# A change to a kernel

A Trainium2 kernel in raw Bass. Each change is traced through the code before it is run; then its result is given, and at the end why.

## The inputs

From the reference program:

~~~python
kernel_name = 'mk_hybrid_d1_jaxref_r8_67dea5'
~~~

The reference program's inputs, by name, type and shape:

~~~text
L0_attn_a_x: float32 [8, 512, 128]
L0_attn_a_Wi: float32 [128, 512]
L0_attn_a_bi: float32 [512]
L0_attn_a_Wx: float32 [256, 384]
L0_attn_a_bx: float32 [384]
L0_attn_a_Wdt: float32 [64, 256]
L0_attn_a_bdt: float32 [256]
L0_attn_a_A_log: float32 [256, 64]
L0_attn_a_Dp: float32 [256]
L0_attn_a_Wo: float32 [256, 128]
L0_attn_a_bo: float32 [128]
L0_attn_a_gamma: float32 [128]
L0_attn_a_beta: float32 [128]
L0_attn_b_Lambda_re: float32 [64]
L0_attn_b_Lambda_im: float32 [64]
L0_attn_b_B: float32 [64, 128, 2]
L0_attn_b_C: float32 [128, 64, 2]
L0_attn_b_D: float32 [128]
L0_attn_b_log_step: float32 [64, 1]
L0_ffn_Wg: float32 [128, 8]
L0_ffn_W1: float32 [8, 128, 256]
L0_ffn_W2: float32 [8, 128, 256]
L0_ffn_W3: float32 [8, 256, 128]
~~~

## The kernel

This version passes the check below. Parts that the changes do not touch are left out, as marked.

~~~python
from contextlib import ExitStack
import concourse.bass as bass
from concourse import mybir
ALU = mybir.AluOpType
ACT = mybir.ActivationFunctionType
F32 = mybir.dt.float32
BF16 = mybir.dt.bfloat16
I32 = mybir.dt.int32
AX_X = mybir.AxisListType.X
NB, L, D = 8, 512, 128
DI, NS = 256, 64
E, HID = 8, 256
TT = L // 128
PAIRS = DI // 2
HALF = PAIRS // 2
QUADS, PER_QUAD = 4, 16
EPS = 1e-5
LOWEST = -1e30
DUOS, DUO_HALF = PAIRS // 2, PAIRS // 4
D_RING, W_RING, H_RING = 2, 5, 6
CHUNKS, PER_CHUNK, B_RING = 8, 4, 2
PER_LOAD = PAIRS // CHUNKS
SUM_AT = 6
WEIGH_LAG, SUM_LAG = 3, 6
ACT_LAG, SILU_LAG, AQ_LAG = 3, 3, 2
PI = 3.141592653589793
MOE_AT = {1: 28, 2: 105}
QUARTER_SLOTS = 11
GATED_STEPS, OUTPUT_STEPS = (2, 3, 7, 8), (9, 13)
FIRST_LATE_TILE, FIRST_LATE_OUTPUT = 8, 3
LATE_OUTPUTS = {3: 0, 4: 7, 5: 14, 6: 18, 7: 23}
IN_THREE = ((1, 1), (1, 2), (1, 3), (2, 1), (2, 3))
TWO_BANKS = ("HGHG", "HGHG")
THREE_BANKS = ("HGYH", "GHGH")
THREE_STEPS = (2, 4, 7, 8)
def silu_at(m, j):
    return MOE_AT[m] + QUARTER_SLOTS * (j // 4)
def is_late_tile(m, j):
    return m == 2 and j >= FIRST_LATE_TILE
def is_late_output(m, e):
    return m == 2 and e >= FIRST_LATE_OUTPUT
def tile_slot(m, j, step=0):
    at = silu_at(m, j) + step
    return max(0, at - PAIRS) if is_late_tile(m, j) else at
def in_three(m, j):
    return (m, j // 4) in IN_THREE
def bank_of(m, j, gated):
    return (THREE_BANKS if in_three(m, j) else TWO_BANKS)[gated][j % 4]
def gated_step(m, j):
    return (THREE_STEPS if in_three(m, j) else GATED_STEPS)[j % 4]
def behind_third(m, e):
    return e % 2 == 1 and in_three(m, 2 * e + 2)
def output_slot(m, e):
    if is_late_output(m, e):
        return LATE_OUTPUTS[e]
    return silu_at(m, 2 * e) + OUTPUT_STEPS[e % 2] + (1 if behind_third(m, e) else 0)
def weigh_slot(m, e, n):
    at = output_slot(m, e) + WEIGH_LAG
    if behind_third(m, e):
        return at + 1 + n
    return at + 1 if e % 2 == 0 and in_three(m, 2 * e + 4) else at + n
S5_AT = output_slot(1, E - 1) + SUM_LAG - 3
GATES_AT, RES_AT = 44, 54
PRE_AT = 70
SETUP_ROWS_AT = PRE_AT + 9
SETUP_AT = PRE_AT + 10
MATRICES_AT = PRE_AT + 11
TURN_AT = PRE_AT + 18
SCALE_AT = 52
LN_AT = [PRE_AT - 6, 7, 16, S5_AT, MOE_AT[2] - 8]
RSTD_LAG, NORM_LAG = 6, 6
ROUTE = 14
FIRST_LOADS, PROJECTION_LOADS, LATE_LOADS, EXPERT_LOADS = 6, 13, 12, 3
GAP_STEP = 7
KINDS = ("late", "post", "pre")
DECAYS, GATES = "natural_log_exp_and_others", "silu_and_others"
PE_STEPS = [
    (5, "post", "Y", "z"), (MOE_AT[1] - 2, "post", "Y", "x1T"), (MOE_AT[1], "post", "Y", "lg1"),
    (S5_AT + 6, "post", "Y", "uT"), (S5_AT + 8, "post", "H", "P1"), (S5_AT + 8, "post", "Y", "P2"),
    (S5_AT + 15, "post", "H", "s5"), (S5_AT + 18, "post", "Y", "s5t"),
    (MOE_AT[2] - 2, "post", "Y", "x3T"), (MOE_AT[2], "post", "Y", "lg2"),
] + [(PRE_AT + _n, "pre", _b, _name) for _n, _b, _name in (
    (0, "H", "xnT"), (2, "G", "in0"), (3, "H", "in1"), (7, "G", "in2"), (8, "H", "in3"), (11, "G", "stepsB"),
    (13, "G", "C0"), (15, "H", "C1"), (16, "G", "dt0"), (24, "H", "dt1"))]
for _m in MOE_AT:
    for _j in range(2 * E):
        _kind = "late" if is_late_tile(_m, _j) else "post"
        PE_STEPS.append((tile_slot(_m, _j), _kind, bank_of(_m, _j, False), f"h{_m}_{_j}"))
        PE_STEPS.append((tile_slot(_m, _j, gated_step(_m, _j)), _kind, bank_of(_m, _j, True), f"g{_m}_{_j}"))
    for _e in range(E):
        PE_STEPS.append((output_slot(_m, _e), "late" if is_late_output(_m, _e) else "post", "Y", f"y{_m}_{_e}"))
PE_STEPS.sort(key=lambda s: (s[0], KINDS.index(s[1])))
SLOT = {name: slot for slot, _, _, name in PE_STEPS}
FIRST_SLOT = dict(SLOT, stepsB=PRE_AT + 6, dt0=PRE_AT + 8, dt1=PRE_AT + 9, in2=PRE_AT + 16, in3=PRE_AT + 17, C0=PRE_AT + 20, C1=PRE_AT + 21)
BANK = {name: bank for _, _, bank, name in PE_STEPS}
def tiles_in(m, late):
    return [j for j in range(2 * E) if is_late_tile(m, j) == late]
def outputs_in(m, late):
    return [e for e in range(E) if is_late_output(m, e) == late]
def tile_of(k):
    return k // HALF, (k % HALF) // QUADS, k % QUADS
def moe_pe(m, late):
    return sorted(([] if late else [(MOE_AT[m], "lg", 0)]) + [(SLOT[f"h{m}_{j}"], "h", j) for j in tiles_in(m, late)]
                  + [(SLOT[f"g{m}_{j}"], "g", j) for j in tiles_in(m, late)]
                  + [(SLOT[f"y{m}_{e}"], "y", e) for e in outputs_in(m, late)], key=lambda s: s[0])
def moe_v(m, late):
    return [(SLOT[f"g{m}_{j}"] + AQ_LAG, j) for j in tiles_in(m, late)]
def moe_act(m, late):
    return sorted([(SLOT[f"h{m}_{j}"] + SILU_LAG, "h", j) for j in tiles_in(m, late)]
                  + ([] if late else [(MOE_AT[m] + GAP_STEP, "gap", 0)])
                  + [(weigh_slot(m, e, n), "y", 2 * e + n) for e in outputs_in(m, late) for n in range(2)],
                  key=lambda s: s[0])
class Turn:
    def __init__(self, b, pre, post, late, pres, posts, lates):
        self.b, self.on, self.done = b, {"pre": pre, "post": post, "late": late}, {"pre": pres, "post": posts, "late": lates}
        self.pre, self.post, self.late = pre, post, late
    def begin(self, bank):
        kinds = [s[1] for s in PE_STEPS if s[2] == bank]
        return 1 + sum((self.done[kind] * kinds.count(kind) for kind in KINDS[1:]), self.done["late"] * kinds.count("late"))
    def before(self, name):
        bank = BANK[name]
        steps = sorted(PE_STEPS, key=lambda s: self.slot(s[3])) if self.b < 0 else PE_STEPS
        return self.begin(bank) + [s[3] for s in steps if s[2] == bank and self.on[s[1]]].index(name)
    def slot(self, name):
        return (FIRST_SLOT if self.b < 0 else SLOT)[name]
def both(one, other):
    left = [[next(g), g] for g in (one, other)]
    while left:
        first = min(left, key=lambda n: n[0])
        yield first[0]
        first[0] = next(first[1], None)
        left = [n for n in left if n[0] is not None]
def known(n, below):
    return isinstance(n, int) and n < below
def weave(pair, tasks):
    todo = [[t, next(t, None)] for t in tasks]
    for slot in range(PAIRS if pair else 0):
        pair(slot)
        for t in todo:
            while t[1] is not None and t[1] <= slot:
                t[1] = next(t[0], None)
    while any(t[1] is not None for t in todo):
        t = min((t for t in todo if t[1] is not None), key=lambda t: t[1])
        t[1] = next(t[0], None)
def hybrid_kernel(nc, x, Wi, bi, Wx, bx, Wdt, bdt, A_log, Dp, Wo, bo, gamma, beta, Lre, Lim, SB, SC, SD, log_step,
                  Wg, W1, W2, W3, c_ident, c_sel, c_wsum, c_rev, u_rows, out):
    d_rows = nc.dram_tensor("d_rows", (NB, DI, L), F32, kind="Internal").ap()
    b_rows = nc.dram_tensor("b_rows", (NB, NS, L), F32, kind="Internal").ap()
    with ExitStack() as ctx:
        def sb(name, shape, dt=F32):
            return ctx.enter_context(nc.sbuf_tensor(name, shape, dt))
        def sem(name):
            return ctx.enter_context(nc.semaphore(name))
# ... lines 154 to 159 left out
        hbi = sb("hbi", [128, 4]); bis = sb("bis", [128, 4]); bxs = sb("bxs", [128, 1]); bxc = sb("bxc", [128, 2])
        bdts = sb("bdts", [128, 2]); dps_ = sb("dps_", [128, 2]); bcs = sb("bcs", [128, 3, D])
        one_col = sb("one_col", [128, 1]); mhalf = sb("mhalf", [128, TT]); minus = sb("minus", [128, TT]); eps = sb("eps", [128, TT])
        al = sb("al", [128, 2 * QUADS, PER_QUAD]); nega = al
        s5p = sb("s5p", [128, 3]); s5w = sb("s5w", [128, 32]); s5i = sb("s5i", [128, 1], I32)
        mb = sb("mb", [128, 2, 128]); mc = sb("mc", [128, 2, 128])
        cosT = sb("cosT", [128, L]); sinT = sb("sinT", [128, L]); rT = sb("rT", [128, L]); sdt = sb("sdt", [128, 1])
        xnew = sb("xnew", [128, TT, D]); xn = sb("xn", [128, TT, D]); xnT = sb("xnT", [128, L])
        th = sb("th", [128, 2, L]); vh = sb("vh", [128, 2, L]); spa, du, dl = th, th, vh
        xs = sb("xs", [128, 2, L]); sres = sb("sres", [128, 2, L])
        steps_and_b = sb("steps_and_b", [128, L]); cm = sb("cm", [128, 2, L])
        dr = sb("dr", [128, 2, QUADS, L]); ur = sb("ur", [128, 2, QUADS, L]); br = sb("br", [128, B_RING, PER_CHUNK, L])
        cg = sb("cg", [128, 2, L]); xd = sb("xd", [128, 2, L]); resa = sb("resa", [128, TT, D])
        w = sb("w", [128, W_RING, 2, L]); h = sb("h", [128, H_RING, 2, L])
        y3 = sb("y3", [128, 2, L])
        z = sb("z", [128, TT, D]); x1 = sb("x1", [128, TT, D]); x2 = sb("x2", [128, TT, D]); nrm = sb("nrm", [128, TT, D]); nT = sb("nT", [128, L])
        bst = sb("bst", [128, 5, TT, 6]); bag = sb("bag", [128, 5, TT, 2]); var = sb("var", [128, 5, TT]); rs = sb("rs", [128, 5, TT]); nm = sb("nm", [128, 5, TT])
        yk = sb("yk", [128, TT, D]); rt = sb("rt", [128, 6, TT, E]); rc = sb("rc", [128, 4, TT])
        tq = sb("tq", [128, 2, L]); sq = sb("sq", [128, 2, L]); aq = sb("aq", [128, 4, L])
        rows, ones1 = aq[0:1, 0, 0:3 * D].rearrange("a (n c) -> a n c", n=3), aq[0:1, 1, 0:128]
        sbt, sct = z[0:NS, 0:2, :].rearrange("p a c -> p (a c)").rearrange("p (h j) -> p h j", j=2), z[:, 2, :].rearrange("p (n j) -> p n j", j=2)
        bb, cc = nrm[0:NS, :, :], x1[:, 0:2, :].rearrange("p j (c n) -> p j c n", c=2)
        zt = [tq[:, 0, :], tq[:, 1, :], sq[:, 0, :], sq[:, 1, :]]
        yT = zt[2]
        banks = {n: ctx.enter_context(nc.psum_tensor("bank" + n, [128, 512], F32)) for n in "HGY"}
        da = [ctx.enter_context(nc.psum_tensor(f"da{j}", [128, 2, 512], F32)) for j in range(D_RING)]
        ys = ctx.enter_context(nc.psum_tensor("ys", [128, 512], F32))
        filled = {n: sem("filled" + n) for n in "HGY"}
        drained = {n: sem("drained" + n) for n in "HGY"}
        first_loads = sem("first_loads"); loads = sem("loads"); late_loads = sem("late_loads"); expert_loads = sem("expert_loads"); halved = sem("halved"); x_in = sem("x_in"); residual_in = sem("residual_in"); x_out = sem("x_out")
        ones_ready = sem("ones_ready"); angles_ready = sem("angles_ready"); rates_ready = sem("rates_ready"); matrices_ready = sem("matrices_ready")
        setup_done = sem("setup_done"); outputs_scaled = sem("outputs_scaled"); setup_chain = sem("setup_chain"); rows_spread = sem("rows_spread")
        matrices_turned = sem("matrices_turned"); setup_a = sem("setup_a"); diagonal_a = sem("diagonal_a")
        steps_stored = [sem("steps_stored0"), sem("steps_stored1")]; inputs_stored = [sem("inputs_stored0"), sem("inputs_stored1")]; b_stored = sem("b_stored")
        delta_in = [sem("delta_in0"), sem("delta_in1")]; input_in = [sem("input_in0"), sem("input_in1")]
        b_in = [sem(f"b_in{c}") for c in range(B_RING)]
        decay_ready = sem("decay_ready"); product_ready = sem("product_ready")
        scanned = sem("scanned"); summed = sem("summed"); ys_taken = sem("ys_taken")
        gate_ready = sem("gate_ready"); skip_ready = sem("skip_ready"); direct_ready = sem("direct_ready"); c_ready = sem("c_ready"); res_ready = sem("res_ready")
        stats_ready = [sem(f"stats_ready{k}") for k in range(5)]; moments_ready = [sem(f"moments_ready{k}") for k in range(5)]
        rstd_ready = [sem(f"rstd_ready{k}") for k in range(5)]; normed = [sem(f"normed{k}") for k in range(5)]
        tanh_ready = sem("tanh_ready"); biased_ready = sem("biased_ready"); abs_ready = sem("abs_ready"); relu_ready = sem("relu_ready"); exp_ready = sem("exp_ready"); log_ready = sem("log_ready")
        inputs_ready = sem("inputs_ready")
        scaled_ready = sem("scaled_ready"); x1_ready = sem("x1_ready"); shifted_ready = sem("shifted_ready")
        gap_ready = sem("gap_ready"); gap_tanh_ready = sem("gap_tanh_ready"); routed = sem("routed")
        weighted = sem("weighted"); added = sem("added")
        sin_ready = sem("sin_ready"); turned_ready = sem("turned_ready"); diagonal_scanned = sem("diagonal_scanned"); real_ready = sem("real_ready")
        block = ctx.enter_context(nc.Block())
        def turns(pre_a, scan, post, late, first=()):
            weave(None, [pre_a(Turn(-1, True, False, False, 0, 0, 0))] + list(first))
            scan(Turn(0, True, False, False, 1, 0, 0))
            scan(Turn(1, True, True, False, 2, 0, 0))
            for b in range(2, NB - 1):
                scan(Turn(b, True, True, True, b + 1, b - 1, b - 2))
            scan(Turn(NB - 1, False, True, True, NB, NB - 2, NB - 3))
            t = Turn(NB, False, True, True, NB, NB - 1, NB - 2)
            weave(None, [late(t), post(t)])
            weave(None, [late(Turn(NB + 1, False, False, True, NB, NB, NB - 1))])
        def tasks_of(t, pre_a, post, late):
            return ([late(t)] if t.late else []) + ([post(t)] if t.post else []) + ([pre_a(t)] if t.pre else [])
        @block.sync
        def _(sp):
            def load(signal, dst, src):
                sp.dma_start(dst, src).then_inc(signal, 16)
            load(x_in, xnew[:, :, :], x[0].rearrange("(a p) c -> p a c", p=128))
            load(first_loads, ident[:, :], c_ident)
            load(first_loads, wi[:, :], Wi)
            load(loads, wx[:, :, :], Wx.rearrange("(k p) n -> p k n", p=128))
            load(loads, wdt[:, :], Wdt)
            load(loads, al[:, :, :], A_log.rearrange("(g i) (j n) -> i j g n", i=32, j=QUADS))
            for n, v in enumerate((bo, gamma, beta)):
                load(loads, rows[:, n, :], v.rearrange("(a n) -> a n", a=1))
            for j in range(2):
                for n, v in enumerate((Lre.rearrange("(p a) -> p a", a=1), Lim.rearrange("(p a) -> p a", a=1), log_step)):
                    load(late_loads, s5p[64 * j:64 * j + 64, n:n + 1], v)
# ... lines 235 to 240 left out
            def store_b(t):
                i = t.b + 1
                sp.wait_ge(drained[BANK["stepsB"]], t.before("stepsB") + 1)
                sp.dma_start(b_rows[i], steps_and_b[NS:2 * NS, :]).then_inc(b_stored, 16)
            def rows_of(rows_, i, half):
                return rows_[i, 128 * half:128 * half + 128, :]
            def store_steps(t, half):
                i = t.b + 1
                sp.wait_ge(drained[BANK[f"dt{half}"]], t.before(f"dt{half}") + 1)
                sp.dma_start(rows_of(d_rows, i, half).rearrange("(i q) t -> q i t", q=QUADS), dl[:, half, :]).then_inc(steps_stored[half], 16)
            def store_inputs(t, half):
                i = t.b + 1
                sp.wait_ge(inputs_ready, 2 * i + half + 1)
                sp.dma_start(rows_of(u_rows, i, half).rearrange("(i q) t -> q i t", q=QUADS), du[:, half, :]).then_inc(inputs_stored[half], 16)
            def spread_rows(rows_, i, half, dst, landed):
                src = rows_of(rows_, i, half).rearrange("(i q) t -> i (q t)", q=QUADS)
                sp.dma_start(dst[:, half, :, :].rearrange("p q t -> p (q t)"), src.unsqueeze(1).to_broadcast([32, QUADS, QUADS * L])).then_inc(landed[half], 16)
            def load_steps(i, half):
                sp.wait_ge(steps_stored[half], 16 * i + 16)
                if not known(i, 1):
                    sp.wait_ge(decay_ready, PAIRS * (i - 1) + HALF * (half + 1))
                spread_rows(d_rows, i, half, dr, delta_in)
            def load_inputs(i, half):
                sp.wait_ge(inputs_stored[half], 16 * i + 16)
                if not known(i, 1):
                    sp.wait_ge(product_ready, DUOS * (i - 1) + DUO_HALF * (half + 1))
                spread_rows(u_rows, i, half, ur, input_in)
            def load_b(chunk):
                i, n0 = chunk // CHUNKS, chunk % CHUNKS * PER_CHUNK % PER_QUAD
                sp.wait_ge(b_stored, 16 * i + 16)
                if not known(chunk, B_RING):
                    sp.wait_ge(product_ready, PER_LOAD // 2 * (chunk - B_RING + 1))
                src = b_rows[i].rearrange("(j n) t -> j (n t)", j=QUADS)[:, n0 * L:(n0 + PER_CHUNK) * L]
                sp.dma_start(br[:, chunk % B_RING, :, :].rearrange("p n t -> p (n t)"),
                             src.unsqueeze(0).to_broadcast([32, QUADS, PER_CHUNK * L])).then_inc(b_in[chunk % B_RING], 16)
# ... lines 276 to 304 left out
            def post(t):
                c = t.b - 1
                yield 0
                if not known(c, 1):
                    sp.wait_ge(moments_ready[4], 4 * c)
                sp.dma_start(x1[:, :, :], x[c].rearrange("(a p) c -> p a c", p=128)).then_inc(residual_in, 16)
            def late(t):
                c = t.b - 2
                yield SLOT["y2_7"] + 8
                sp.wait_ge(added, 2 * E * (c + 1))
                sp.dma_start(out[c].rearrange("(a p) c -> p a c", p=128), x2[:, :, :]).then_inc(x_out, 16)
            def scan(t):
                def pair(k):
                    if k % PER_LOAD == 0 and not (k == 0 and known(t.b, 1)) and (t.pre or k < PAIRS - PER_LOAD):
                        load_b(CHUNKS * t.b + k // PER_LOAD + 1)
                    if k == 0 and not known(t.b, 1):
                        load_steps(t.b, 1)
                        load_inputs(t.b, 1)
                weave(pair, tasks_of(t, pre_a, post, late))
# ... lines 324 to 326 left out
        def _(pe):
            def claim(t, name):
                pe.wait_ge(drained[BANK[name]], t.before(name))
                return banks[BANK[name]]
            def is_filled(t, name, ins):
                ins.then_inc(filled[BANK[name]], 1)
            def turn_tiles(t, name, src):
                p = claim(t, name)
                for a in range(TT):
                    ins = nc.tensor.transpose(p[:, a * 128:(a + 1) * 128], src(a), ident[:, :])
                is_filled(t, name, ins)
# ... lines 338 to 340 left out
            def setup():
                yield SETUP_ROWS_AT
                pe.wait_ge(loads, 16 * PROJECTION_LOADS)
                pe.wait_ge(ones_ready, 1)
                nc.tensor.matmul(ys[:, 0:3 * D], ones1, rows[:, :, :].rearrange("a n c -> a (n c)"),
                                 start=True, stop=True).then_inc(rows_spread, 1)
            def diagonal_setup():
                yield MATRICES_AT
                pe.wait_ge(late_loads, 16 * LATE_LOADS)
                pe.wait_ge(matrices_ready, 1)
                for j in range(4):
                    nc.tensor.transpose(banks["Y"][:, j * 64:(j + 1) * 64], bb[:, j, :], ident[0:64, 0:64])
                for j in range(2):
                    ins = nc.tensor.transpose(banks["Y"][:, 256 + j * 128:256 + (j + 1) * 128], cc[:, j, :, :].rearrange("h c p -> h (c p)"), ident[:, :])
                ins.then_inc(matrices_turned, 1)
            def pre_a(t):
# ... lines 357 to 360 left out
                def inputs(ms):
                    for m in ms:
                        yield t.slot(f"in{m}")
                        p = claim(t, f"in{m}")
                        if m == 0:
                            pe.wait_ge(drained[BANK["xnT"]], t.before("xnT") + 1)
                        is_filled(t, f"in{m}", nc.tensor.matmul(p[:, :], wi[:, m * 128:(m + 1) * 128], xnT[:, :],
                                                                start=True, stop=True))
                def project(name, lhs):
                    p = claim(t, name)
                    if name == "stepsB":
                        for m in range(2):
                            pe.wait_ge(drained[BANK[f"in{m}"]], t.before(f"in{m}") + 1)
                    for k in range(2):
                        ins = nc.tensor.matmul(p[:, :], lhs(k), xs[:, k, :], start=(k == 0), stop=(k == 1))
                    is_filled(t, name, ins)
                def steps():
                    for m in range(2):
                        yield t.slot(f"dt{m}")
                        p = claim(t, f"dt{m}")
                        if m == 0:
                            pe.wait_ge(drained[BANK["stepsB"]], t.before("stepsB") + 1)
                        is_filled(t, f"dt{m}", nc.tensor.matmul(p[:, :], wdt[:, m * 128:(m + 1) * 128], steps_and_b[0:NS, :],
                                                                start=True, stop=True))
                def gates():
                    for m in range(2):
                        yield t.slot(f"C{m}")
                        project(f"C{m}", lambda k: wx[:, k, 2 * NS + 128 * m:2 * NS + 128 * m + 128])
                def steps_b():
                    yield t.slot("stepsB")
                    project("stepsB", lambda k: wx[:, k, 0:2 * NS])
# ... lines 392 to 402 left out
            def moe(t, m, is_late):
# ... lines 404 to 411 left out
                for slot, name, n in moe_pe(m, is_late):
# ... lines 413 to 423 left out
                    else:
# ... lines 425 to 428 left out
                        else:
                            pe.wait_ge(drained[gated], t.before(f"g{m}_{2 * n + 1}") + 1)
                        if n == 0:
                            pe.wait_ge(outputs_scaled, QUADS)
# ... lines 433 to 437 left out
            def post(t):
# ... lines 439 to 457 left out
                for k, name in enumerate(("P1", "P2")):
                    p = claim(t, name)
                    if k == 0:
                        pe.wait_ge(drained[BANK["uT"]], t.before("uT") + 1)
                    is_filled(t, name, nc.tensor.matmul(p[:, :], mb[:, k, :], nT[:, :], start=True, stop=True))
                yield SLOT["s5"]
                p = claim(t, "s5")
                pe.wait_ge(real_ready, c + 1)
                nc.tensor.matmul(p[:, :], mc[:, 0, :], zt[0], start=True, stop=False)
                pe.wait_ge(drained[BANK["P2"]], t.before("P2") + 1)
                is_filled(t, "s5", nc.tensor.matmul(p[:, :], mc[:, 1, :], zt[1], start=False, stop=True))
                yield SLOT["s5t"]
                pe.wait_ge(drained[BANK["s5"]], t.before("s5") + 1)
                turn_tiles(t, "s5t", lambda a: yT[:, a * 128:(a + 1) * 128])
                yield from moe(t, 2, False)
            def late(t):
                yield from moe(t, 2, True)
            def scan(t):
                def sum_states(group):
                    n, half = group % PER_QUAD, group // PER_QUAD
                    pe.wait_ge(scanned, PAIRS * t.b + 4 * group + 4)
                    if n == 0:
                        if known(32 * t.b + group, 1):
                            pe.wait_ge(setup_done, 1)
                        else:
                            pe.wait_ge(ys_taken, 2 * t.b + half)
                    for q in range(QUADS):
                        ins = nc.tensor.matmul(ys[32 * q:32 * q + 32, :], wsum[:, :], h[:, (DUOS * t.b + 2 * group + q // 2) % H_RING, q % 2, :],
                                               start=(n == 0), stop=(n == PER_QUAD - 1))
                    ins.then_inc(summed, 1)
                def pair(k):
                    if k % 4 == SUM_AT % 4 and k >= SUM_AT:
                        sum_states((k - SUM_AT) // 4)
                def tail():
                    yield PAIRS
                    for group in range((PAIRS - 1 - SUM_AT) // 4 + 1, PAIRS // 4):
                        sum_states(group)
# ... lines 495 to 497 left out
        def _(act):
            A = nc.scalar.activation
            def got(t, name):
                act.wait_ge(filled[BANK[name]], t.before(name) + 1)
                return banks[BANK[name]]
            def copy_out(t, name, dst, src=None, func=ACT.Copy, **kw):
                p = got(t, name)
                A(dst, p[:, :] if src is None else src(p), func, **kw).then_inc(drained[BANK[name]], 1)
            def load_columns(signal, dst, src, at, n):
                for m in range(n):
                    act.dma_start(dst[:, m:m + 1], src[at + 128 * m:at + 128 * (m + 1)].rearrange("(p a) -> p a", a=1)).then_inc(signal, 16)
            load_columns(first_loads, bis, bi, 0, 4)
            load_columns(loads, bxs, bx, 0, 1)
# ... lines 511 to 514 left out
            def setup():
                yield PRE_AT + 4
                act.wait_ge(loads, 16 * PROJECTION_LOADS)
                A(al[:, :, :], al[:, :, :], ACT.Exp).then_inc(setup_a, 1)
            def diagonal_setup():
                yield PRE_AT + 4
                act.wait_ge(late_loads, 16 * LATE_LOADS)
                A(s5w[:, 0:1], s5p[:, 2:3], ACT.Exp).then_inc(diagonal_a, 1)
                act.wait_ge(rates_ready, 1)
                A(s5w[:, 3:4], s5w[:, 2:3], ACT.Exp).then_inc(diagonal_a, 1)
                yield SLOT["in1"] + ACT_LAG + 1
                act.wait_ge(angles_ready, 1)
                A(s5w[:, 6:7], s5w[:, 4:5], ACT.Sin).then_inc(diagonal_a, 1)
                A(s5w[:, 7:8], s5w[:, 5:6], ACT.Sin).then_inc(diagonal_a, 1)
                act.preload_act_table_set(DECAYS)
            def normalize(k, i, at, src, dst):
                yield at + NORM_LAG + (2 if k == 2 else 0)
                act.wait_ge(rstd_ready[k], 4 * i + 4)
                for a in range(TT):
                    A(dst[:, a, :], src[:, a, :], ACT.Identity, bias=nm[:, k, a:a + 1], scale=rs[:, k, a:a + 1]).then_inc(normed[k], 1)
            def pre_a(t):
                i = t.b + 1
                yield from normalize(0, i, LN_AT[0], xnew, xn)
                yield SLOT["xnT"] + ACT_LAG
                copy_out(t, "xnT", xnT[:, :])
                def silus(ms):
                    for m in ms:
                        yield t.slot(f"in{m}") + ACT_LAG
                        if m % 2 == 0:
                            act.preload_act_table_set(GATES)
                        p = got(t, f"in{m}")
                        if m == 0:
                            act.wait_ge(first_loads, 16 * FIRST_LOADS)
                        dst = xs[:, m, :] if m < 2 else sres[:, m - 2, :]
                        A(dst, p[:, :], ACT.Silu, bias=bis[:, m:m + 1]).then_inc(drained[BANK[f"in{m}"]], 1)
                def tanhs():
                    for m in range(4):
                        yield SLOT[f"in{m}"] + ACT_LAG
                        p = got(t, f"in{m}")
                        if m == 0 and known(i, 2):
                            act.wait_ge(halved, 1)
                        if m >= 2:
                            act.wait_ge(drained[BANK[f"in{m - 2}"]], t.before(f"in{m - 2}") + 1)
                        else:
                            act.wait_ge(steps_stored[m], 16 * i)
                            act.wait_ge(inputs_stored[m], 16 * i)
                        A(th[:, m % 2, :], p[:, :], ACT.Tanh, bias=hbi[:, m:m + 1], scale=0.5).then_inc(tanh_ready, 1)
                        A(p[:, :], p[:, :], ACT.Identity, bias=hbi[:, m:m + 1], scale=0.5).then_inc(biased_ready, 1)
                def steps_b():
                    yield t.slot("stepsB") + ACT_LAG
                    if not known(i, 1):
                        act.wait_ge(b_stored, 16 * i)
                    copy_out(t, "stepsB", steps_and_b[:, :], None, ACT.Identity, bias=bxs[:, 0:1])
                def gates():
                    for m in range(2):
                        yield t.slot(f"C{m}") + ACT_LAG
                        if m == 0 and not known(i, 1):
                            act.wait_ge(gate_ready, 2 * i)
                        copy_out(t, f"C{m}", cm[:, m, :], None, ACT.Identity, bias=bxc[:, m:m + 1])
                def steps():
                    for m in range(2):
                        yield t.slot(f"dt{m}") + ACT_LAG
                        p = got(t, f"dt{m}")
                        if not known(i, 1):
                            act.wait_ge(drained[BANK[f"in{m + 2}"]], t.before(f"in{m + 2}") + 1)
                        A(spa[:, m, :], p[:, :], ACT.Abs, bias=bdts[:, m:m + 1]).then_inc(abs_ready, 1)
                        A(p[:, :], p[:, :], ACT.Relu, bias=bdts[:, m:m + 1]).then_inc(relu_ready, 1)
                    yield t.slot("dt1") + ACT_LAG + 1
                    if not known(i, 1):
                        act.preload_act_table_set(DECAYS)
                    act.wait_ge(abs_ready, 2 * i + 2)
                    A(spa[:, :, :], spa[:, :, :], ACT.Exp, scale=-1.0).then_inc(exp_ready, 1)
                    yield t.slot("dt1") + ACT_LAG + 2
                    act.wait_ge(exp_ready, i + 1)
                    A(spa[:, :, :], spa[:, :, :], ACT.Ln, bias=one_col[:, 0:1]).then_inc(log_ready, 1)
                if known(i, 1):
                    yield from silus(range(2))
                    yield from steps_b()
                    yield from steps()
                    yield from silus(range(2, 4))
                    act.preload_act_table_set(DECAYS)
                    yield from gates()
                else:
                    yield from tanhs()
                    yield from steps_b()
                    yield from gates()
                    yield from steps()
            def moe(t, m, is_late):
                c = t.b - 2 if is_late else t.b - 1
                if not is_late:
                    yield SLOT[f"x{2 * m - 1}T"] + ACT_LAG
                    copy_out(t, f"x{2 * m - 1}T", nT[:, :])
                w0 = 3 * E * (2 * c + m - 1)
                a0 = E * (2 * c + m - 1)
                for slot, name, j in moe_act(m, is_late):
                    yield slot
                    if name == "h":
                        p = got(t, f"h{m}_{j}")
                        A(zt[j % 4], p[:, :], ACT.Silu).then_inc(drained[BANK[f"h{m}_{j}"]], 1)
                    elif name == "gap":
                        act.wait_ge(gap_ready, 2 * c + m)
                        A(rc[:, 2, :], rc[:, 3, :], ACT.Tanh, scale=0.5).then_inc(gap_tanh_ready, 1)
                    else:
                        e, n = j // 2, j % 2
                        p = got(t, f"y{m}_{e}")
                        if e == 0 and n == 0:
                            act.wait_ge(drained[BANK[f"lg{m}"]], t.before(f"lg{m}") + 1)
                        if n == 0 and not (e == 0 and known(a0, 1)):
                            act.wait_ge(added, a0 + e)
                        for a in range(2 * n, 2 * n + 2):
                            ins = A(yk[:, a, :], p[:, a * 128:(a + 1) * 128], ACT.Copy, scale=rt[:, 0, a, e:e + 1])
                            if a < TT - 1:
                                ins.then_inc(weighted, 1)
                        if n == 1:
                            ins.then_inc(drained[BANK[f"y{m}_{e}"]], 1)
            def post(t):
                c = t.b - 1
                yield from normalize(1, c, LN_AT[1], z, nrm)
                yield from normalize(2, c, LN_AT[2], x1, nrm)
                yield from moe(t, 1, False)
                yield from normalize(3, c, LN_AT[3], x1, nrm)
                yield SLOT["uT"] + ACT_LAG
                copy_out(t, "uT", nT[:, :])
                yield from normalize(4, c, LN_AT[4], x2, nrm)
                yield from moe(t, 2, False)
            def late(t):
                yield from moe(t, 2, True)
            def skips(t):
                b = t.b
                for half in range(2):
                    yield GATES_AT + 3 * half
                    if half == 0 and t.post:
                        act.wait_ge(filled[BANK["z"]], t.before("z") + 1)
                    A(xd[:, half, :], xs[:, half, :], ACT.Copy, scale=dps_[:, half:half + 1]).then_inc(skip_ready, 1)
            def scan(t):
                def pair(k):
                    half, n, q = tile_of(k)
                    duo = k // 2
                    if k == 0 and known(t.b, 1):
                        act.wait_ge(setup_done, 1)
                    if k % HALF == 0:
                        act.wait_ge(delta_in[half], 16 * t.b + 16)
                    if not known(PAIRS * t.b + k, 2 * D_RING):
                        act.wait_ge(scanned, PAIRS * t.b + k - 2 * D_RING + 1)
                    A(da[duo % D_RING][:, k % 2, 1:L], dr[:, half, q, 1:L], ACT.Exp,
                      scale=nega[:, QUADS * half + q, n:n + 1]).then_inc(decay_ready, 1)
                weave(pair, [skips(t)] + tasks_of(t, pre_a, post, late))
            turns(pre_a, scan, post, late, [setup(), diagonal_setup()])
        @block.gpsimd
        def _(pool):
            G = nc.gpsimd
            def rstd(k, i, at):
                yield at
                pool.wait_ge(moments_ready[k], 4 * i + 4)
                G.tensor_tensor(var[:, k, :], bag[:, k, :, 1], eps[:, :], ALU.add).then_inc(rstd_ready[k], 1)
                pool.wait_ge(rstd_ready[k], 4 * i + 1)
                G.tensor_tensor(rs[:, k, :], var[:, k, :], mhalf[:, :], ALU.pow).then_inc(rstd_ready[k], 1)
                pool.wait_ge(rstd_ready[k], 4 * i + 2)
                G.tensor_tensor(nm[:, k, :], bag[:, k, :, 0], rs[:, k, :], ALU.mult).then_inc(rstd_ready[k], 1)
                pool.wait_ge(rstd_ready[k], 4 * i + 3)
                G.tensor_tensor(nm[:, k, :], nm[:, k, :], minus[:, :], ALU.mult).then_inc(rstd_ready[k], 1)
            def scale_outputs():
                for n in range(QUADS):
                    yield SCALE_AT + 3 * n
                    if n == 0:
                        pool.wait_ge(expert_loads, 16 * EXPERT_LOADS)
                    part = w3[:, 2 * n:2 * n + 2, :, :].rearrange("p e k c -> p (e k c)")
                    G.tensor_scalar(part, part, 0.5, None, ALU.mult).then_inc(outputs_scaled, 1)
            def pre_a(t):
                i = t.b + 1
                yield from rstd(0, i, LN_AT[0] + RSTD_LAG)
                for half in range(2):
                    yield t.slot("dt1") + 12 + half
                    if half == 0:
                        for m in range(4):
                            pool.wait_ge(drained[BANK[f"in{m}"]], t.before(f"in{m}") + 1)
                    pool.wait_ge(drained[BANK[f"dt{half}"]], t.before(f"dt{half}") + 1)
                    G.tensor_tensor(du[:, half, :], dl[:, half, :], xs[:, half, :], ALU.mult).then_inc(inputs_ready, 1)
            def expert_sums(t, m, is_late):
                c = t.b - 2 if is_late else t.b - 1
                total = (x1, x2)[m - 1]
                for e in outputs_in(m, is_late):
                    yield SLOT[f"y{m}_{e}"] + SUM_LAG
                    pool.wait_ge(weighted, 3 * (E * (2 * c + m - 1) + e + 1))
                    pool.wait_ge(drained["Y"], t.before(f"y{m}_{e}") + 1)
                    if e > 0:
                        pool.wait_ge(added, E * (2 * c + m - 1) + e)
                    G.tensor_tensor(total[:, :, :], total[:, :, :], yk[:, :, :], ALU.add).then_inc(added, 1)
            def post(t):
                c = t.b - 1
                yield from rstd(1, c, LN_AT[1] + RSTD_LAG)
                pool.wait_ge(residual_in, 16 * c + 16)
                G.tensor_tensor(x1[:, :, :], x1[:, :, :], bcs[:, 2:3, :].to_broadcast([128, TT, D]), ALU.add).then_inc(shifted_ready, 1)
                yield LN_AT[1] + NORM_LAG + 4
                pool.wait_ge(normed[1], 4 * c + 4)
                G.tensor_tensor(nrm[:, :, :], nrm[:, :, :], bcs[:, 1:2, :].to_broadcast([128, TT, D]), ALU.mult).then_inc(scaled_ready, 1)
                pool.wait_ge(scaled_ready, c + 1)
                pool.wait_ge(shifted_ready, c + 1)
                G.tensor_tensor(x1[:, :, :], nrm[:, :, :], x1[:, :, :], ALU.add).then_inc(x1_ready, 1)
                yield from rstd(2, c, LN_AT[2] + RSTD_LAG)
                yield from expert_sums(t, 1, False)
# ... lines 716 to 718 left out
            def late(t):
                yield from expert_sums(t, 2, True)
            def gates(t):
# ... lines 722 to 735 left out
                pool.wait_ge(normed[0], 4 * b + 4)
                G.tensor_tensor(resa[:, :, :], xn[:, :, :], bcs[:, 0:1, :].to_broadcast([128, TT, D]), ALU.add).then_inc(res_ready, 1)
            def scan(t):
                def pair(k):
# ... lines 740 to 758 left out
        def _(v):
            V = nc.vector
            step = [0]
            def got(t, name):
                v.wait_ge(filled[BANK[name]], t.before(name) + 1)
                return banks[BANK[name]]
            def drain(name, ins):
                ins.then_inc(drained[BANK[name]], 1)
            def link(ins):
                step[0] += 1
                ins.then_inc(setup_chain, 1)
            def settle():
                v.wait_ge(setup_chain, step[0])
            def chain(ins):
                link(ins)
                settle()
# ... lines 775 to 785 left out
            def setup():
                yield SETUP_ROWS_AT + 1
                for j in range(D_RING):
                    chain(V.memset(da[j][:, :, 0:1], 0.0))
                chain(V.tensor_reduce(wsum[:, :], ident[:, :].rearrange("p (i j) -> p i j", j=QUADS), AX_X, ALU.add))
                v.wait_ge(setup_a, 1)
                chain(V.tensor_scalar(nega[:, :, :], al[:, :, :], -1.0, None, ALU.mult))
                v.wait_ge(rows_spread, 1)
                chain(V.tensor_copy(bcs[:, :, :].rearrange("p n c -> p (n c)"), ys[:, 0:3 * D]))
                v.sem_inc(setup_done, 1)
            def diagonal_setup():
                S = lambda n: s5w[:, n:n + 1]
# ... lines 798 to 848 left out
                link(V.scalar_tensor_tensor(bb[:, 0, :], sbt[:, :, 0], fr, bb[:, 3, :], ALU.mult, ALU.subtract))
                link(V.scalar_tensor_tensor(bb[:, 1, :], sbt[:, :, 1], fr, bb[:, 2, :], ALU.mult, ALU.add))
                settle()
                link(V.tensor_copy(bb[:, 2, :], bb[:, 1, :]))
# ... lines 853 to 860 left out
                while n < L:
# ... lines 862 to 867 left out
                    link(V.scalar_tensor_tensor(cosT[:, n:2 * n], cosT[:, 0:n], c_, one, ALU.mult, ALU.subtract))
                    link(V.scalar_tensor_tensor(sinT[:, n:2 * n], sinT[:, 0:n], c_, two, ALU.mult, ALU.add))
                    link(V.scalar_tensor_tensor(c_next, c_, c_, S(19), ALU.mult, ALU.subtract))
                    settle()
                    c_, c_next, s_, s_next = c_next, c_, s_next, s_
                    n *= 2
                link(V.tensor_scalar(rT[:, :], cosT[:, :], 0.0, er, ALU.mult, ALU.add))
                v.wait_ge(matrices_turned, 1)
                link(V.tensor_copy(mb[:, :, :].rearrange("p n c -> p (n c)"), banks["Y"][:, 0:256]))
                link(V.tensor_copy(mc[:, :, :].rearrange("p n c -> p (n c)"), banks["Y"][:, 256:512]))
                settle()
                v.sem_inc(drained["Y"], 1)
            def moments(k, i, at, src):
                yield at
                for a in range(TT):
                    ins = V.bn_stats(bst[:, k, a, :], src[:, a, :]).then_inc(stats_ready[k], 1)
                v.wait_ge(stats_ready[k], 4 * i + 4)
                for a in range(TT):
                    ins = V.bn_aggr(bag[:, k, a, :], bst[:, k, a, :]).then_inc(moments_ready[k], 1)
            def pre_a(t):
                i = t.b + 1
                yield LN_AT[0]
                v.wait_ge(x_in, 16 * i + 16)
                yield from moments(0, i, LN_AT[0], xnew)
                for m in range(0 if known(i, 1) else 4):
                    yield SLOT[f"in{m}"] + 3
                    if m == 0:
                        v.wait_ge(gate_ready, 2 * i)
                        v.wait_ge(direct_ready, 2 * i)
                    v.wait_ge(tanh_ready, 4 * (i - 1) + m + 1)
                    v.wait_ge(biased_ready, 4 * (i - 1) + m + 1)
                    dst = xs[:, m, :] if m < 2 else sres[:, m - 2, :]
                    drain(f"in{m}", V.scalar_tensor_tensor(dst, th[:, m % 2, :], 1.0, banks[BANK[f"in{m}"]][:, :], ALU.add, ALU.mult))
                for m in range(2):
                    yield t.slot("dt1") + 6 + m
                    v.wait_ge(relu_ready, 2 * i + m + 1)
                    v.wait_ge(log_ready, i + 1)
                    drain(f"dt{m}", V.tensor_tensor(dl[:, m, :], spa[:, m, :], banks[BANK[f"dt{m}"]][:, :], ALU.add))
                if known(i, 1):
                    yield t.slot("C1") + 5
                for m in range(2):
                    v.wait_ge(drained[BANK[f"C{m}"]], t.before(f"C{m}") + 1)
                v.sem_inc(c_ready, 1)
            def take_sums(b, half, t, at):
                yield at
                v.wait_ge(summed, PAIRS // 4 * b + HALF // 4 * (half + 1))
                v.wait_ge(gate_ready, 2 * b + half + 1)
                if half == 0 and t.post:
                    v.wait_ge(filled[BANK["z"]], t.before("z") + 1)
                V.tensor_tensor(y3[:, half, :], ys[:, :], cg[:, half, :], ALU.mult).then_inc(ys_taken, 1)
            def routing(t, m):
                c = t.b - 1
                yield SLOT[f"lg{m}"] + 1
                p = got(t, f"lg{m}")
                done = [0]
                r0 = ROUTE * (2 * c + m - 1)
                def link(ins):
                    done[0] += 1
                    ins.then_inc(routed, 1)
                    v.wait_ge(routed, r0 + done[0])
                def R(n):
                    if n in (1, 3, 5):
                        return rt[:, n, :, :]
                    return p[:, TT * E * (n + 1):TT * E * (n + 2)].rearrange("p (a e) -> p a e", e=E)
                largest = [rc[:, 0, :], p[:, 256:256 + TT], rc[:, 1, :]]
                spread = lambda ap: ap.unsqueeze(2).to_broadcast([128, TT, E])
                revb = rev[:, :].unsqueeze(1).to_broadcast([128, TT, E])
                logits = p[:, 0:TT * E].rearrange("p (a e) -> p a e", e=E)
                src = logits
                for n in range(2):
                    link(V.tensor_reduce(largest[n], src, AX_X, ALU.max))
                    link(V.tensor_tensor(R(0), src, spread(largest[n]), ALU.is_equal))
                    link(V.tensor_tensor(R(0), R(0), revb, ALU.mult))
# ... lines 941 to 943 left out
                    if n == 0:
                        link(V.scalar_tensor_tensor(R(3), R(1), LOWEST, logits, ALU.mult, ALU.add))
                        src = R(3)
                        yield SLOT[f"lg{m}"] + 2
                V.tensor_tensor(rc[:, 3, :], largest[1], largest[0], ALU.subtract).then_inc(gap_ready, 1)
                link(V.tensor_tensor(R(4), R(2), R(1), ALU.subtract))
                link(V.tensor_tensor(R(5), R(2), R(1), ALU.add))
                yield SLOT[f"lg{m}"] + 5
                v.wait_ge(gap_tanh_ready, 2 * c + m)
                link(V.tensor_tensor(R(4), R(4), spread(rc[:, 2, :]), ALU.mult))
                drain(f"lg{m}", V.tensor_tensor(rt[:, 0, :, :], R(4), R(5), ALU.add))
                v.wait_ge(drained[BANK[f"lg{m}"]], t.before(f"lg{m}") + 1)
                assert done[0] == ROUTE, done[0]
            def moe_tiles(t, m, is_late):
                c = t.b - 2 if is_late else t.b - 1
                for slot, n in moe_v(m, is_late):
                    yield slot
                    p = got(t, f"g{m}_{n}")
                    v.wait_ge(drained[BANK[f"h{m}_{n}"]], t.before(f"h{m}_{n}") + 1)
                    if is_late and not is_late_output(m, n // 2 - 2):
                        v.wait_ge(filled["Y"], t.begin("Y"))
                    elif n >= 4:
                        v.wait_ge(filled["Y"], t.before(f"y{m}_{n // 2 - 2}") + 1)
                    drain(f"g{m}_{n}", V.tensor_tensor(aq[:, n % 4, :], zt[n % 4], p[:, :], ALU.mult))
            def post(t):
# ... lines 969 to 973 left out
                drain("z", V.tensor_tensor(z[:, :, :].rearrange("p a c -> p (a c)"), p[:, :],
                                           resa[:, :, :].rearrange("p a c -> p (a c)"), ALU.add))
                v.wait_ge(drained[BANK["z"]], t.before("z") + 1)
                yield from moments(1, c, LN_AT[1], z)
                yield LN_AT[2]
# ... lines 979 to 989 left out
                yield SLOT["P1"] + 2
                v.wait_ge(drained[BANK["P1"]], t.before("P1") + 1)
                v.wait_ge(sin_ready, c + 1)
                V.tensor_tensor(p2[:, :], zt[2], p2[:, :], ALU.add).then_inc(turned_ready, 1)
                yield SLOT["P1"] + 3
                v.wait_ge(turned_ready, c + 1)
                V.tensor_tensor_scan(p2[:, :], rT[:, :], p2[:, :], 0.0, ALU.mult, ALU.add).then_inc(diagonal_scanned, 1)
                yield SLOT["P1"] + 4
                v.wait_ge(diagonal_scanned, c + 1)
# ... lines 999 to 1008 left out
                drain("s5t", V.tensor_tensor(flat(x2), flat(x1), p[:, :], ALU.add))
                v.wait_ge(drained[BANK["s5t"]], t.before("s5t") + 1)
                yield from moments(4, c, LN_AT[4], x2)
                yield from both(moe_tiles(t, 2, False), routing(t, 2))
            def late(t):
                yield from moe_tiles(t, 2, True)
            def scan(t):
                def pair(k):
                    duo = k // 2
                    v.wait_ge(decay_ready, PAIRS * t.b + k + 1)
                    if k % 2 == 0:
                        v.wait_ge(product_ready, DUOS * t.b + duo + 1)
                        if not known(DUOS * t.b + duo, H_RING):
                            v.wait_ge(summed, (DUOS * t.b + duo - H_RING) // 2 + 1)
                    turn_duo = DUOS * t.b + duo
                    V.tensor_tensor_scan(h[:, turn_duo % H_RING, k % 2, :], da[duo % D_RING][:, k % 2, :], w[:, turn_duo % W_RING, k % 2, :],
                                         0.0, ALU.mult, ALU.add).then_inc(scanned, 1)
                weave(pair, [take_sums(t.b, 0, t, HALF + SUM_AT - 1)]
                      + tasks_of(t, pre_a, post, late))
            turns(pre_a, scan, post, late, [setup(), diagonal_setup()])
_INS = ['L0_attn_a_x', 'L0_attn_a_Wi', 'L0_attn_a_bi', 'L0_attn_a_Wx', 'L0_attn_a_bx', 'L0_attn_a_Wdt', 'L0_attn_a_bdt',
# ... lines 1030 to 1032 left out
def kernel(**inputs):
# ... lines 1034 to 1046 left out
    for name, a in [(n, inputs[n]) for n in _INS] + list(constants.items()):
        a = _np.ascontiguousarray(a)
        arrays[f"in_{name}_dram"] = a
        args.append(nc.dram_tensor(f"in_{name}_dram", a.shape, _mybir.dt.from_np(a.dtype), kind="ExternalInput").ap())
    args.append(nc.dram_tensor("u_rows", (8, 256, 512), _mybir.dt.float32, kind="Internal").ap())
    args.append(nc.dram_tensor("out_0_dram", (8, 512, 128), _mybir.dt.float32, kind="ExternalOutput").ap())
# ... lines 1053 to 1056 left out
~~~

## The check

Each version is built for the chip and then run in the instruction-level simulator with its race detector on. The run must end, and the outputs must be finite and agree with the reference within bounds. A version can fail by a data race, a semaphore race, a deadlock, NaN or inf, wrong values, a read of memory that it has not written, or a refusal by the build. The simulator fills memory that was never written with NaN and refuses most reads of bytes that still belong to an earlier tile. The race detector takes semaphore waits and drains, with what follows from them, as order. Queue order serves between TensorE's matmuls and transposes, except in the row-tile case below; on another engine it does not order a compute instruction's write after an earlier compute instruction's read, whatever the distance. It also counts as data races, when nothing orders them, two engines on one PSUM bank and 32-partition quadrant, reads included; two matmuls from different row tiles of one tiling mode into one bank and quadrant; and two Pool instructions in which different Q7 cores both read or both write the same 16 partitions, the cores being counted from each operand's start partition. A wait on an engine's compute instruction covers its earlier compute instructions. Most reads of SBUF or PSUM bytes last written under another tensor's name are refused, padding included.

## Change 1, to the kernel above

~~~diff
--- before.py
+++ after.py
@@ -73,7 +73,7 @@
 FIRST_LOADS, PROJECTION_LOADS, LATE_LOADS, EXPERT_LOADS = 6, 13, 12, 3
 GAP_STEP = 7
 KINDS = ("late", "post", "pre")
-DECAYS, GATES = "natural_log_exp_and_others", "silu_and_others"
+DECAYS, GATES, STEPS = "natural_log_exp_and_others", "silu_and_others", "softplus"
 PE_STEPS = [
     (5, "post", "Y", "z"), (MOE_AT[1] - 2, "post", "Y", "x1T"), (MOE_AT[1], "post", "Y", "lg1"),
     (S5_AT + 6, "post", "Y", "uT"), (S5_AT + 8, "post", "H", "P1"), (S5_AT + 8, "post", "Y", "P2"),
@@ -198,7 +198,7 @@
         gate_ready = sem("gate_ready"); skip_ready = sem("skip_ready"); direct_ready = sem("direct_ready"); c_ready = sem("c_ready"); res_ready = sem("res_ready")
         stats_ready = [sem(f"stats_ready{k}") for k in range(5)]; moments_ready = [sem(f"moments_ready{k}") for k in range(5)]
         rstd_ready = [sem(f"rstd_ready{k}") for k in range(5)]; normed = [sem(f"normed{k}") for k in range(5)]
-        tanh_ready = sem("tanh_ready"); biased_ready = sem("biased_ready"); abs_ready = sem("abs_ready"); relu_ready = sem("relu_ready"); exp_ready = sem("exp_ready"); log_ready = sem("log_ready")
+        tanh_ready = sem("tanh_ready"); biased_ready = sem("biased_ready");
         inputs_ready = sem("inputs_ready")
         scaled_ready = sem("scaled_ready"); x1_ready = sem("x1_ready"); shifted_ready = sem("shifted_ready")
         gap_ready = sem("gap_ready"); gap_tanh_ready = sem("gap_tanh_ready"); routed = sem("routed")
@@ -572,21 +572,12 @@
                             act.wait_ge(gate_ready, 2 * i)
                         copy_out(t, f"C{m}", cm[:, m, :], None, ACT.Identity, bias=bxc[:, m:m + 1])
                 def steps():
+                    yield t.slot("dt1") + ACT_LAG
+                    act.preload_act_table_set(STEPS)
                     for m in range(2):
-                        yield t.slot(f"dt{m}") + ACT_LAG
                         p = got(t, f"dt{m}")
-                        if not known(i, 1):
-                            act.wait_ge(drained[BANK[f"in{m + 2}"]], t.before(f"in{m + 2}") + 1)
-                        A(spa[:, m, :], p[:, :], ACT.Abs, bias=bdts[:, m:m + 1]).then_inc(abs_ready, 1)
-                        A(p[:, :], p[:, :], ACT.Relu, bias=bdts[:, m:m + 1]).then_inc(relu_ready, 1)
-                    yield t.slot("dt1") + ACT_LAG + 1
-                    if not known(i, 1):
-                        act.preload_act_table_set(DECAYS)
-                    act.wait_ge(abs_ready, 2 * i + 2)
-                    A(spa[:, :, :], spa[:, :, :], ACT.Exp, scale=-1.0).then_inc(exp_ready, 1)
-                    yield t.slot("dt1") + ACT_LAG + 2
-                    act.wait_ge(exp_ready, i + 1)
-                    A(spa[:, :, :], spa[:, :, :], ACT.Ln, bias=one_col[:, 0:1]).then_inc(log_ready, 1)
+                        A(dl[:, m, :], p[:, :], ACT.Softplus, bias=bdts[:, m:m + 1]).then_inc(drained[BANK[f"dt{m}"]], 1)
+                    act.preload_act_table_set(DECAYS)
                 if known(i, 1):
                     yield from silus(range(2))
                     yield from steps_b()
@@ -898,13 +889,7 @@
                     v.wait_ge(biased_ready, 4 * (i - 1) + m + 1)
                     dst = xs[:, m, :] if m < 2 else sres[:, m - 2, :]
                     drain(f"in{m}", V.scalar_tensor_tensor(dst, th[:, m % 2, :], 1.0, banks[BANK[f"in{m}"]][:, :], ALU.add, ALU.mult))
-                for m in range(2):
-                    yield t.slot("dt1") + 6 + m
-                    v.wait_ge(relu_ready, 2 * i + m + 1)
-                    v.wait_ge(log_ready, i + 1)
-                    drain(f"dt{m}", V.tensor_tensor(dl[:, m, :], spa[:, m, :], banks[BANK[f"dt{m}"]][:, :], ALU.add))
-                if known(i, 1):
-                    yield t.slot("C1") + 5
+                yield t.slot("C1") + 5
                 for m in range(2):
                     v.wait_ge(drained[BANK[f"C{m}"]], t.before(f"C{m}") + 1)
                 v.sem_inc(c_ready, 1)
~~~

### Trace

1. Hunks in order.
   - Constants: adds `STEPS = "softplus"`.
   - Semaphores: drops `abs_ready`, `relu_ready`, `exp_ready`, `log_ready`.
   - ScalarE `steps()`: Abs, Relu, Exp, Ln become one Softplus per half. It goes from bank G (dt0) or H (dt1) into `dl`, and increments `drained`. Two table preloads surround the pair, and the wait on `drained` of in2/in3 is gone.
   - VectorE `pre_a`: the two adds that wrote `dl` go, and `yield t.slot("C1") + 5` now applies to every i.

2. Buffers. `spa, du, dl = th, th, vh`, so `dl` is `vh` and `spa` shared `th` with `du`. ScalarE now writes `vh` and no longer touches `th` in `steps()`. Operands are [128, 512] fp32 from a 2 KiB PSUM bank to SBUF, with a [128,1] bias from `bdts`. The Trainium skill's ScalarE page allows a PSUM source and a per-partition bias pointer, so the form is legal.

3. Can Softplus overwrite `dl` while its previous readers still use it? The readers for i-1 are the DMA in `store_steps` and Pool's `G.tensor_tensor(du..., dl..., xs...)`. For i = 1, ScalarE ran `act.wait_ge(steps_stored[m], 16 * i)` and `act.wait_ge(inputs_stored[m], 16 * i)` earlier, for both m, at slots 75 and 76. A value of 16 in `steps_stored` means that the DMA read ended. `inputs_stored` follows `sp.wait_ge(inputs_ready, 2 * i + half + 1)`, so Pool's read ended too. At i = 7 the waits are for 112, in the same way. Those two waits close it, for the earlier Softplus write as well.

4. Readers of the new `dl`: `store_steps` and Pool both wait on `drained[BANK["dt…"]]` at `before + 1`. That increment now rides on the Softplus that writes the bytes, one per half as before. Counts per bank stay equal: one for G, one for H.

5. The removed wait on in2/in3 protected `th` from the Abs write. Who writes `th` after VectorE's last read of it? Pool's `du`, which first runs `pool.wait_ge(drained[BANK[f"in{m}"]], ...)` for m = 0..3. The next tanh waits on `inputs_stored`. No overwrite is left unordered.

6. That chain also carried VectorE's `sres` writes into `c_ready`: in2/in3 drained, then Abs, Ln, `log_ready`, then the increment. `v.sem_inc(c_ready, 1)` now follows only the waits on C0 and C1. Does completion of in2 and in3 still follow? Steady slots with `PRE_AT = 70`: G holds in0 72, in2 77, stepsB 81, C0 83, dt0 86; H holds xnT 70, in1 73, in3 78, C1 85, dt1 94. The claim of C0 needs in2's drain, and the claim of C1 needs in3's. So `drained` at `before("C1") + 1` implies that both `sres` writes landed. At i = 0, in2/in3 have first slots 86/87 and C0/C1 90/91, so the same holds. The consumer in Pool's gates is partly left out, but this order is as strong as before for what is printed.

7. VectorE now meets the C waits at slot 90 in steady turns, where earlier it met them after 101. Could it block something C1 needs? C1 shares H with P1 at `S5_AT + 8`: `output_slot(1, 7)` = 61 + 13 = 74, `S5_AT` = 77, so P1 is at 85, and the sort puts post before pre. C1 needs P1 drained. VectorE itself waits for that drain at `SLOT["P1"] + 2` = 87, so any VectorE drain of P1 comes earlier in its queue than slot 90. ScalarE's C1 copy is at 88. Its decays there need `scanned` for tile k-4, so 84 at k = 88, which VectorE issues before 90. uT is copied on ScalarE at 86. No cycle appears on these lines. The lines that drain P1 and s5 are left out.

8. dt0 is now read by ScalarE at 97 instead of 89. Does anything need G meanwhile? Moe tiles for m = 1 end near 69, those for m = 2 start at 105, and late tiles lie near slots 0 to 20. Previously VectorE drained dt0 at 100, so G becomes free sooner. dt1's claim needs s5 (H, 92) drained, and ScalarE already waited for dt1 at 97 before the change. Nothing new hangs on it. In the first turn dt0/dt1 are at 78/79, ScalarE at 82, and in2 at 86 claims G after that drain.

9. Bank conflicts: VectorE no longer reads the dt banks, and ScalarE's Relu write back into them is gone. Each bank has PE filling, ScalarE reading, then PE claiming after `drained`. Those three are in order.

10. Tables. `STEPS` is loaded, two Softplus follow with no yield between, then `DECAYS` returns, so no decay Exp falls inside. In the first turn the order is Sin at 77 with `DECAYS`, stepsB Identity at 79, Softplus at 82, then `silus(range(2, 4))` preloading `GATES` at 89. Is a set called `"softplus"` known, and does the simulator evaluate `ACT.Softplus`? The ScalarE page lists functions with an ellipsis and names only some sets, so the Trainium skill does not say. Open, and the sole legality doubt.

11. Bias arrival: `bdts` is a load column as before. ScalarE's `act.wait_ge(loads, 16 * PROJECTION_LOADS)` in `setup` at 74 precedes slot 82; the line that loads `bdts` is left out. `one_col` loses its printed reader, harmlessly. The printed code has no leftover wait on the four removed semaphores.

12. Values: the old form was max(u,0) + ln(1 + exp(-|u|)), which is softplus(u) with u = p + bias. The new form computes the same function with the same bias, so only table error differs.

13. Weighing: no race, missing write or cycle was found. The riskiest access is ScalarE's new write of `dl` against the previous turn's DMA, closed by `act.wait_ge(steps_stored[m], 16 * i)`. The earlier C waits on VectorE come next and are cleared by the wait at slot 87. What remains is a refusal over the set name or the function. The forecast is a pass.

Verdict before the run: it passes the check (chance of passing: 70 in 100).

### Result

The version passed the check. It also gave the right result on a Trainium2 chip.

## Why change 1 passed

A near version deadlocked:

~~~text
DeadlockException: Deadlock detected!
simulate(): machine quiescent with 24 timeline(s) still parked — deadlock:
  Core 0: ACT waits for DVE, DVE waits for ACT.
  Core 0: ACT is stuck at I-5135 (Activation, kernel.py:653): scanned (Sem138) is 82 and must be >= 83. DVE I-11569 (TensorScalarPtr, kernel.py:1013) would add 1, but comes 2 instructions after I-11565, where DVE is stuck; 941 more instructions would add to it.
  Core 0: DVE is stuck at I-11565 (EventSemaphore, just before kernel.py:1013): drainedG (Sem104) is 9 and must be >= 10. ACT I-5138 (Activation, kernel.py:505) would add 1, but comes 2 instructions after I-5135, where ACT is stuck; 247 more instructions would add to it.
[cut]
~~~

From that version to this one:

~~~diff
--- before.py
+++ after.py
@@ -199,5 +199,5 @@
         stats_ready = [sem(f"stats_ready{k}") for k in range(5)]; moments_ready = [sem(f"moments_ready{k}") for k in range(5)]
         rstd_ready = [sem(f"rstd_ready{k}") for k in range(5)]; normed = [sem(f"normed{k}") for k in range(5)]
-        tanh_ready = sem("tanh_ready"); biased_ready = sem("biased_ready"); abs_ready = sem("abs_ready"); relu_ready = sem("relu_ready"); exp_ready = sem("exp_ready"); log_ready = sem("log_ready")
+        tanh_ready = sem("tanh_ready"); biased_ready = sem("biased_ready");
         inputs_ready = sem("inputs_ready")
         scaled_ready = sem("scaled_ready"); x1_ready = sem("x1_ready"); shifted_ready = sem("shifted_ready")
@@ -573,11 +573,8 @@
                         copy_out(t, f"C{m}", cm[:, m, :], None, ACT.Identity, bias=bxc[:, m:m + 1])
                 def steps():
+                    yield t.slot("dt1") + ACT_LAG
+                    act.preload_act_table_set(STEPS)
                     for m in range(2):
-                        yield t.slot(f"dt{m}") + ACT_LAG
                         p = got(t, f"dt{m}")
-                        if not known(i, 1):
-                            act.wait_ge(drained[BANK[f"in{m + 2}"]], t.before(f"in{m + 2}") + 1)
-                        if m == 0:
-                            act.preload_act_table_set(STEPS)
                         A(dl[:, m, :], p[:, :], ACT.Softplus, bias=bdts[:, m:m + 1]).then_inc(drained[BANK[f"dt{m}"]], 1)
                     act.preload_act_table_set(DECAYS)
@@ -893,6 +890,5 @@
                     dst = xs[:, m, :] if m < 2 else sres[:, m - 2, :]
                     drain(f"in{m}", V.scalar_tensor_tensor(dst, th[:, m % 2, :], 1.0, banks[BANK[f"in{m}"]][:, :], ALU.add, ALU.mult))
-                if known(i, 1):
-                    yield t.slot("C1") + 5
+                yield t.slot("C1") + 5
                 for m in range(2):
                     v.wait_ge(drained[BANK[f"C{m}"]], t.before(f"C{m}") + 1)
~~~

The riskiest spot is VectorE's wait for C0 and C1. The old `dl` adds at `t.slot("dt1") + 6 + m` (slots 100 and 101) held it back. With them gone, only `yield t.slot("C1") + 5` does.

The near version lacked that yield for i ≥ 1. Its wait followed in3's drain at slot 78 + 3 = 81. The message fits: `scanned` is 82 (tiles 0 to 81), and DVE is stuck on `drainedG` ≥ 10, which is `t.before("C0") + 1` = 1 + 5 + 3 + 1 at `t.b` = 0. ACT is stuck at `scanned` ≥ 83, the decay for k = 86 (86 - 4 + 1). The C0 copy, at slot 83 + 3 = 86, comes 2 instructions behind that decay. Each queue holds what the other needs.

In the passing version the wait comes after the scan of k = 90. That scan needs `decay_ready` for k = 90, which ACT issues after the C0 and C1 copies at slots 86 and 88. Those copies are thus never behind a decay that needs a later scan.

The deciding rule is the skill page's strict FIFO queues for ScalarE and VectorE, plus the slot numbers in the code. `dl` is kept safe by the `steps_stored` and `inputs_stored` waits.

The trace in hindsight. The forecast was right. Step 7 decided it: it asked whether VectorE, held at the earlier C waits, could block something that C1 needs, and set the slot 90 wait against ScalarE's C1 copy at 88 and its decays.

Step 13 is false in "cleared by the wait at slot 87". That wait is on P1's drain. The C waits are cleared by the yield to slot 85 + 5 = 90, behind copies at 83 + 3 = 86 and 85 + 3 = 88.

The pass, with the correct chip run, settles step 10's doubt over the name `"softplus"` and `ACT.Softplus`. Steps 6 and 7 noted left-out lines (Pool's gates, the drains of P1 and s5). Step 11 did so for the `bdts` load.

To carry over. When removing work that happened to delay a wait on an in-order queue, recompute the slot where the wait now lands. Check that the awaited instruction on the other engine is not queued behind one that needs this engine's later work.
